# A change to a kernel

A Trainium2 kernel in raw Bass. Each change is traced through the code before it is run; then its result is given, and at the end why.

## The inputs

From the reference program:

~~~python
kernel_name = 'mk_vit_tower_d1_tok_img768_r4_2c705b'
~~~

The reference program's inputs, by name, type and shape:

~~~text
x: float32 [32, 3, 96, 96]
L0_tok_W1: float32 [768, 768]
L0_tok_b1: float32 [768]
L0_tok_W2: float32 [768, 192]
L0_tok_b2: float32 [192]
L0_attn_W_qkv: float32 [192, 4608]
L0_attn_b_qkv: float32 [4608]
L0_attn_W_proj: float32 [1536, 192]
L0_attn_b_proj: float32 [192]
L0_ffn_gate_weight: float32 [16, 192]
L0_ffn_Wg: float32 [16, 768, 192]
L0_ffn_Wu: float32 [16, 768, 192]
L0_ffn_Wd: float32 [16, 192, 768]
L0_ffn_Ws_g: float32 [384, 192]
L0_ffn_Ws_u: float32 [384, 192]
L0_ffn_Ws_d: float32 [192, 384]
~~~

## The kernel

This version passes the check below. Parts that the changes do not touch are left out, as marked.

~~~python
from contextlib import ExitStack
import concourse.bass as bass
import concourse.mybir as mybir
F32 = mybir.dt.float32
BF16 = mybir.dt.bfloat16
U32 = mybir.dt.uint32
ACT = mybir.ActivationFunctionType
ALU = mybir.AluOpType
AX = mybir.AxisListType
IMAGES, SEQ, D = 32, 36, 192
N = IMAGES * SEQ
PATCH = 16
IN_DIM = 3 * PATCH * PATCH
HID = 768
HEADS = 8
QKV = HEADS * D
E, F_EXP, TOP_K, F_SH = 16, 768, 2, 384
CAP = N * TOP_K // E
EPS = 1e-5
G = 288
NG = N // G
T = 96
NT = G // T
KI = IN_DIM // 128
KH = HID // 128
DM, DR = 128, D - 128
PAIR = 72
BP = 4
NB = G // 9 // BP
BW = BP * PAIR
NQK = 24
HC = CAP // 2
KF = F_EXP // 128
KS = F_SH // 128
ROUNDS = CAP // 8
LN_LINKS = 13
ds = bass.ds
def wait(eng, sem, value):
    if not isinstance(value, int) or value > 0:
        eng.wait_ge(sem, value)
class Chain:
    def __init__(self, eng, sem, start=0):
        self.eng, self.sem, self.n, self.off = eng, sem, start, 0
# ... lines 44 to 47 left out
    def loop(self, turn, per):
        self.n, self.per, self.off = 0, per, turn * per
    def end(self):
        assert self.n == self.per, (self.n, self.per)
def layer_norm(dve, link, src, ln, turn, s_var, s_std, xtok_free, s_xtok, spare):
    dve.memset(spare, 0.0)
    for t in range(NT):
        dve.bn_stats(ln["stats"][:, t, :], src(t)).then_inc(ln["s_stat"], 1)
    dve.wait_ge(ln["s_stat"], turn * NT + NT)
    dve.memset(spare, 0.0)
    for t in range(NT - 1):
        dve.bn_aggr(ln["mv"][:, t, :], ln["stats"][:, t, :])
    link(dve.bn_aggr(ln["mv"][:, NT - 1, :], ln["stats"][:, NT - 1, :]))
    ve, std, rs, rt = ln["ve"], ln["std"], ln["rs"], ln["rt"]
    dve.tensor_scalar(ve[:, :], ln["mv"][:, :, 1], EPS, None, ALU.add).then_inc(s_var, 1)
    dve.wait_ge(s_std, turn + 1)
    link(dve.reciprocal(rs[:, :], std[:, :]))
    link(dve.tensor_tensor(rt[:, :], rs[:, :], rs[:, :], ALU.mult))
    link(dve.tensor_tensor(rt[:, :], rt[:, :], ve[:, :], ALU.mult))
    link(dve.tensor_scalar(rt[:, :], rt[:, :], -0.5, 1.5, ALU.mult, ALU.add))
    link(dve.tensor_tensor(rs[:, :], rs[:, :], rt[:, :], ALU.mult))
    xtok_free()
    for t in range(NT):
        ins = dve.tensor_scalar(ln["xtok"][:, t, :], src(t), ln["mv"][:, t, 0:1], rs[:, t:t + 1],
                                ALU.subtract, ALU.mult)
        ins.then_inc(s_xtok, 1)
LN_LINKS = 6
def vit_moe_kernel(nc, xT, W1, b1, W2, b2, Wqk, bqk, Wv, bv, Wp, bp, blocks, gateT, Wgu, Wd, Wsgu, Wsd, out):
    with ExitStack() as ctx:
        def sb(name, shape, dt=F32):
            return ctx.enter_context(nc.sbuf_tensor(name, shape, dt))
        def sem(name):
            return ctx.enter_context(nc.semaphore(name))
        out_rows = out.rearrange("a b c -> (a b) c")
        v_dram = nc.dram_tensor("v_scratch", [N, QKV], F32, kind="Internal").ap()
        x3_dram = nc.dram_tensor("x3_scratch", [N, D], F32, kind="Internal").ap()
        ident = sb("ident", [128, 128])
        h_all = sb("h_all", [T, NG * NT, D])
        x2Tm = sb("x2Tm", [DM, N])
        x2Tr = sb("x2Tr", [DR, N])
        x3Tm = sb("x3Tm", [DM, N])
        x3Tr = sb("x3Tr", [DR, N])
# ... lines 90 to 94 left out
              "xtok": sb("xtok", [T, NT, D])}
        xtok, ve, std = ln["xtok"], ln["ve"], ln["std"]
        wqkm = sb("wqkm", [DM, NQK, 128])
        wqkr = sb("wqkr", [DR, NQK, 128])
        bqks = sb("bqks", [128, NQK])
# ... lines 100 to 103 left out
        B = [ctx.enter_context(nc.psum_tensor(f"bank{i}", [128, 512], F32)) for i in range(6)]
        ps67 = ctx.enter_context(nc.psum_tensor("bank67", [128, 1024], F32))
# ... lines 106 to 108 left out
        with ExitStack() as st:
            def sb(name, shape, dt=F32):
                return st.enter_context(nc.sbuf_tensor(name, shape, dt))
            def sem(name):
                return st.enter_context(nc.semaphore(name))
# ... lines 114 to 147 left out
            def _(sp):
                for g in range(NG):
                    sp.dma_start(xs[:, g, :, :], xT[g]).then_inc(s_x[g], 16)
                    if g == 0:
                        for m in range(KH):
                            sp.dma_start(w1[:, m, :, :], W1[m]).then_inc(s_w1[m], 16)
                        sp.dma_start(b1s[:, :], b1).then_inc(s_small, 16)
                        sp.dma_start(b2s[:, :], b2.partition_broadcast(T)).then_inc(s_small, 16)
                        sp.dma_start(bvs[:, :], bv.partition_broadcast(T)).then_inc(s_small, 16)
                        sp.dma_start(w2[:, :, :], W2).then_inc(s_w2v, 16)
                        sp.dma_start(wvm[:, :], Wv[0:DM, :]).then_inc(s_w2v, 16)
                        sp.dma_start(wvr[:, :], Wv[DM:D, :]).then_inc(s_w2v, 16)
                sp.dma_start(wqkm[:, :, :], Wqk[0:DM]).then_inc(s_watt, 16)
                sp.dma_start(wqkr[:, :, :], Wqk[DM:D]).then_inc(s_watt, 16)
                sp.dma_start(bqks[:, :], bqk).then_inc(s_watt, 16)
                sp.dma_start(wpm[:, :, :], Wp[0:DM]).then_inc(s_watt, 16)
                sp.dma_start(wpr[:, :, :], Wp[DM:D]).then_inc(s_watt, 16)
                sp.dma_start(bps[:, :], bp.partition_broadcast(T)).then_inc(s_watt, 16)
                sp.dma_start(blk[:, :], blocks).then_inc(s_watt, 16)
                with sp.Fori(0, NG) as g:
                    for t in range(NT):
                        sp.wait_ge(s_vsb, g * 9 + 3 * t + 3)
                        sp.dma_start(v_dram[ds(g * G + t * T, T), :], vtok[:, t, :]).then_inc(s_vout[t], 16)
                for t in range(NT):
                    sp.wait_ge(s_vout[t], 16 * NG)
                sp.wait_ge(s_watt, 7 * 16)
            @block.gpsimd
            def _(pool):
                pool.memset(pspare[:, :], 0.0)
                pool.memset(ident[:, :], 0.0).then_inc(s_id, 1)
                pool.wait_ge(s_id, 1)
                pool.affine_select(out=ident[:, :], in_=ident[:, :], compare_op=ALU.not_equal, fill=1.0, base=0,
                                   pattern=[[-1, 128]], channel_multiplier=1).then_inc(s_id, 1)
            @block.tensor
            def _(pe):
                def tok1(g):
                    for m in range(KH):
                        if isinstance(g, int) and g == 0:
                            pe.wait_ge(s_w1[m], 16)
                        wait(pe, s_hT, g * KH + m - 1)
                        for k in range(KI):
                            x = xs[:, ds(g, 1), k, :].rearrange("p a b -> p (a b)")
                            ins = pe.matmul(B[m % 2][:, 0:G], w1[:, m, k, :], x, start=(k == 0), stop=(k == KI - 1))
                        ins.then_inc(s_tok1, 1)
                def tok2(g):
                    pe.wait_ge(s_hT, g * KH + KH)
                    wait(pe, s_hsum, g)
                    for t in range(NT):
                        for k in range(KH):
                            ins = pe.matmul(tok_ps[:, t, :], hT[:, k, t * T:(t + 1) * T], w2[:, k, :],
                                            start=(k == 0), stop=(k == KH - 1))
                    ins.then_inc(s_tok2, 1)
                def turn_and_v(g):
                    pe.wait_ge(s_xtok, g * NT + NT)
                    wait(pe, s_x2a, g * 2)
                    wait(pe, s_x2d, g * 2)
                    for t in range(NT):
                        pe.transpose(B[2][:, t * T:(t + 1) * T], xtok[:, t, 0:DM], ident[0:T, 0:T])
                    for t in range(NT):
                        ins = pe.transpose(B[3][0:DR, t * T:(t + 1) * T], xtok[:, t, DM:D], ident[0:T, 0:T])
                    ins.then_inc(s_x2ps, 1)
                    pe.wait_ge(s_x2a, g * 2 + 1)
                    pe.wait_ge(s_x2d, g * 2 + 1)
                    for t in range(NT):
                        for c in range(3):
                            i = 3 * t + c
                            wait(pe, s_vsb, g * 9 + (i - 1 if i else 0))
                            o = B[4 + i % 2][0:T, :]
                            cs = slice(c * 512, (c + 1) * 512)
                            pe.matmul(o, x2gm[:, t * T:(t + 1) * T], wvm[:, cs], start=True, stop=False)
                            pe.matmul(o, x2gr[:, t * T:(t + 1) * T], wvr[:, cs],
                                      start=False, stop=True).then_inc(s_v, 1)
                pe.wait_ge(s_x[0], 16)
                tok1(0)
                pe.wait_ge(s_w2v, 48)
                pe.wait_ge(s_id, 2)
                for g in range(1, NG):
                    pe.wait_ge(s_x[g], 16)
                tok2(0)
                tok1(1)
                turn_and_v(0)
                with pe.Fori(1, NG - 1) as g:
                    tok2(g)
                    tok1(g + 1)
                    turn_and_v(g)
                tok2(NG - 1)
                turn_and_v(NG - 1)
            @block.scalar
            def _(act):
                def hidden(g, m):
                    act.wait_ge(s_tok1, g * KH + m + 1)
                    act.activation(hT[:, m, :], B[m % 2][:, 0:G], ACT.Relu, bias=b1s[:, m:m + 1]).then_inc(s_hT, 1)
                def root(g):
                    act.wait_ge(s_var, g + 1)
                    act.activation(std[:, :], ve[:, :], ACT.Sqrt).then_inc(s_std, 1)
                def turned(g):
                    act.wait_ge(s_x2ps, g + 1)
                    act.activation(x2gm[:, :], B[2][:, 0:G], ACT.Copy).then_inc(s_x2a, 1)
                    act.activation(x2Tm[:, ds(g * G, G)], B[2][:, 0:G], ACT.Copy).then_inc(s_x2a, 1)
                act.wait_ge(s_small, 48)
                for m in range(KH):
                    hidden(0, m)
                with act.Fori(0, NG - 1) as g:
                    hidden(g + 1, 0)
                    root(g)
                    for m in range(1, KH):
                        hidden(g + 1, m)
                    turned(g)
                root(NG - 1)
                turned(NG - 1)
            @block.vector
            def _(dve):
                link = Chain(dve, s_dve)
                dve.wait_ge(s_small, 48)
                def group(g):
                    link.loop(g, LN_LINKS + 1)
                    dve.wait_ge(s_tok2, g + 1)
                    dve.tensor_tensor(hsum[:, :, :], tok_ps, b2s[:, None, :].broadcast_to([T, NT, D]),
                                      ALU.add).then_inc(s_hsum, 1)
                    dve.wait_ge(s_hsum, g + 1)
                    link(dve.tensor_scalar(h_all[:, ds(g * NT, NT), :], hsum[:, :, :], 0.0, None, ALU.max))
                    def xtok_free():
                        wait(dve, s_x2ps, g)
                    layer_norm(dve, link, lambda t: h_all[:, ds(g * NT + t, 1), :].rearrange("p a d -> p (a d)"),
                               ln, g, s_var, s_std, xtok_free, s_xtok, spare)
                    dve.wait_ge(s_x2ps, g + 1)
                    dve.tensor_copy(x2gr[:, :], B[3][0:DR, 0:G]).then_inc(s_x2d, 1)
                    dve.tensor_copy(x2Tr[:, ds(g * G, G)], B[3][0:DR, 0:G]).then_inc(s_x2d, 1)
                    for t in range(NT):
                        wait(dve, s_vout[t], g * 16)
                        for c in range(3):
                            i = 3 * t + c
                            cs = slice(c * 512, (c + 1) * 512)
                            dve.wait_ge(s_v, g * 9 + i + 1)
                            dve.tensor_tensor(vtok[:, t, cs], B[4 + i % 2][0:T, :], bvs[:, cs],
                                              ALU.add).then_inc(s_vsb, 1)
                    link.end()
                group(0)
                with dve.Fori(1, NG) as g:
                    group(g)
        with ExitStack() as st:
            def sb(name, shape, dt=F32):
                return st.enter_context(nc.sbuf_tensor(name, shape, dt))
            def sem(name):
                return st.enter_context(nc.semaphore(name))
            qm = sb("qm", [DM, G, HEADS])
            qr = sb("qr", [DR, G, HEADS])
            km = sb("km", [DM, G, HEADS])
            kr = sb("kr", [DR, G, HEADS])
            vp = sb("vp", [PAIR, NB * BP, D])
            om = sb("om", [DM, G, HEADS])
            orr = sb("orr", [DR, G, HEADS])
            pr = sb("pr", [PAIR, 2, BP, PAIR])
            pt = sb("pt", [PAIR, 2, BW])
            mx = sb("mx", [PAIR, 2, BP])
            sm = sb("sm", [PAIR, 2, BP])
            ri = sb("ri", [PAIR, 2, BP])
            blkb = sb("blkb", [2, 2 * PAIR], BF16)
            s_blk = sem("s_blk")
            s_qk = sem("s_qk")
            s_qka = sem("s_qka")
            s_qkd = sem("s_qkd")
            s_vin = sem("s_vin")
            s_e = sem("s_e")
            s_max = sem("s_max")
            s_sub = sem("s_sub")
            s_exp = sem("s_exp")
            s_sum = sem("s_sum")
            s_rec = sem("s_rec")
            s_prob = sem("s_prob")
            s_at = sem("s_at")
            s_atsb = sem("s_atsb")
            s_o = sem("s_o")
            s_oa = sem("s_oa")
            s_od = sem("s_od")
            s_proj = sem("s_proj")
            s_hsum = sem("s_hsum2")
            s_var = sem("s_var2")
            s_std = sem("s_std2")
            s_xtok = sem("s_xtok2")
            s_x3out = sem("s_x3out")
            s_dve = sem("s_dve2")
            ln["s_stat"] = sem("s_stat2")
            block = st.enter_context(nc.Block())
            RING = NQK + 2
            HALF = RING // 2
            def items(g):
                return g * RING - 2 if not isinstance(g, int) or g > 0 else 0
            def halves(g):
                return g * HALF - 1 if not isinstance(g, int) or g > 0 else 0
            @block.sync
            def _(sp):
                def group(g):
                    wait(sp, s_o, g * NB)
                    sp.dma_start(vp[:, :, :], v_dram[ds(g * G, G), :].rearrange(
                        "(n t) (j d) -> (t j) n d", t=9, j=HEADS)).then_inc(s_vin, 16)
                    sp.wait_ge(s_xtok, g * NT + NT)
                    for t in range(NT):
                        sp.dma_start(x3_dram[ds(g * G + t * T, T), :], xtok[:, t, :]).then_inc(s_x3out, 16)
                group(0)
                with sp.Fori(1, NG) as g:
                    group(g)
                sp.wait_ge(s_x3out, 16 * NT * NG)
            @block.tensor
            def _(pe):
                def ring_free(g, i):
                    done = i // 2
                    if isinstance(g, int) and halves(g) + done == 0:
                        return
                    pe.wait_ge(s_qka if i % 2 == 0 else s_qkd, halves(g) + done)
                def x3_turn(g, at):
                    pe.wait_ge(s_xtok, g * NT + NT)
                    ring_free(g + 1, at)
                    ring_free(g + 1, at + 1)
                    for t in range(NT):
                        ins = pe.transpose(B[0][:, t * T:(t + 1) * T], xtok[:, t, 0:DM], ident[0:T, 0:T])
                    ins.then_inc(s_qk, 1)
                    for t in range(NT):
                        ins = pe.transpose(B[1][0:DR, t * T:(t + 1) * T], xtok[:, t, DM:D], ident[0:T, 0:T])
                    ins.then_inc(s_qk, 1)
                def scores(g, b):
                    if not isinstance(g, int) or g or b >= 2:
                        pe.wait_ge(s_sub, g * NB + b - 1)
                    for p in range(BP):
                        o = B[2 + b % 2][0:PAIR, p * PAIR:(p + 1) * PAIR]
                        ts = slice((b * BP + p) * 9, (b * BP + p + 1) * 9)
                        pe.matmul(o, blkb[:, 0:PAIR], blkb[:, PAIR:2 * PAIR], start=True, stop=False)
                        pe.matmul(o, qm[:, ts, :].rearrange("p t j -> p (t j)"),
                                  km[:, ts, :].rearrange("p t j -> p (t j)"), start=False, stop=False)
                        ins = pe.matmul(o, qr[:, ts, :].rearrange("p t j -> p (t j)"),
                                        kr[:, ts, :].rearrange("p t j -> p (t j)"), start=False, stop=True)
                    ins.then_inc(s_e, 1)
                def turn_probs(g, b):
                    pe.wait_ge(s_prob, g * NB + b + 1)
                    if not isinstance(g, int) or g or b >= 2:
                        pe.wait_ge(s_atsb, g * NB + b - 1)
                    for p in range(BP):
                        ins = pe.transpose(B[4 + b % 2][0:PAIR, p * PAIR:(p + 1) * PAIR], pr[:, b % 2, p, :],
                                           ident[0:PAIR, 0:PAIR])
                    ins.then_inc(s_at, 1)
                def weigh(g, b):
                    pe.wait_ge(s_atsb, g * NB + b + 1)
                    if not isinstance(g, int) or g or b:
                        pe.wait_ge(s_oa, g * NB + b)
                        pe.wait_ge(s_od, g * NB + b)
                    for p in range(BP):
                        cs = slice(p * PAIR, (p + 1) * PAIR)
                        pe.matmul(B[6][:, cs], vp[:, b * BP + p, 0:DM], pt[:, b % 2, cs], start=True, stop=True)
                        ins = pe.matmul(B[7][0:DR, cs], vp[:, b * BP + p, DM:D], pt[:, b % 2, cs],
                                        start=True, stop=True)
                    ins.then_inc(s_o, 1)
                def group(g):
                    first = isinstance(g, int)
                    for i in range(NQK):
                        ring_free(g, i)
                        pe.matmul(B[i % 2][:, 0:G], wqkm[:, i, :], x2Tm[:, ds(g * G, G)], start=True, stop=False)
                        pe.matmul(B[i % 2][:, 0:G], wqkr[:, i, :], x2Tr[:, ds(g * G, G)],
                                  start=False, stop=True).then_inc(s_qk, 1)
                    if not first:
                        x3_turn(g - 1, NQK)
                    pe.wait_ge(s_qka, halves(g) + NQK // 2)
                    pe.wait_ge(s_qkd, halves(g) + NQK // 2)
                    pe.wait_ge(s_vin, g * 16 + 16)
                    scores(g, 0)
                    scores(g, 1)
                    for b in range(NB + 1):
                        if b + 2 < NB:
                            scores(g, b + 2)
                        if b < NB:
                            turn_probs(g, b)
                        if b >= 1:
                            weigh(g, b - 1)
                    pe.wait_ge(s_oa, g * NB + NB)
                    pe.wait_ge(s_od, g * NB + NB)
                    for t in range(NT):
                        for j in range(HEADS):
                            pe.matmul(tok_ps[:, t, :], om[:, t * T:(t + 1) * T, j], wpm[:, j, :],
                                      start=(j == 0), stop=False)
                            ins = pe.matmul(tok_ps[:, t, :], orr[:, t * T:(t + 1) * T, j], wpr[:, j, :],
                                            start=False, stop=(j == HEADS - 1))
                    ins.then_inc(s_proj, 1)
                pe.wait_ge(s_watt, 7 * 16)
                pe.wait_ge(s_blk, 1)
# ... lines 431 to 435 left out
            def ring_item(eng, g, i, evac):
                eng.wait_ge(s_qk, items(g) + i + 1)
                m, r = (qm, qr) if i < NQK // 2 else (km, kr)
                p, w = (i % 12) // 3, i % 3
                wait(eng, s_e, g * NB)
                if w < 2:
                    return evac(m[:, :, 2 * p + w], B[i % 2][:, 0:G], bqks[:, i:i + 1])
                evac(r[:, :, 2 * p], B[i % 2][0:DR, 0:G], bqks[0:DR, i:i + 1])
                return evac(r[:, :, 2 * p + 1], B[i % 2][DR:128, 0:G], bqks[DR:128, i:i + 1])
            @block.scalar
            def _(act):
                def evac(o, i, bias):
                    return act.activation(o, i, ACT.Identity, bias=bias)
                def root(g):
                    act.wait_ge(s_var, g + 1)
                    act.activation(std[:, :], ve[:, :], ACT.Sqrt).then_inc(s_std, 1)
                def x3_main(g, at):
                    act.wait_ge(s_qk, items(g + 1) + at + 1)
                    act.activation(x3Tm[:, ds(g * G, G)], B[0][:, 0:G], ACT.Copy).then_inc(s_qka, 1)
                def group(g):
                    for i in range(0, NQK, 2):
                        ring_item(act, g, i, evac).then_inc(s_qka, 1)
                    if not isinstance(g, int):
                        x3_main(g - 1, NQK)
                    for s in range(NB + 2):
                        if s < NB:
                            act.wait_ge(s_sub, g * NB + s + 1)
                            act.activation(pr[:, s % 2, :, :], pr[:, s % 2, :, :], ACT.Exp).then_inc(s_exp, 1)
                        if 1 <= s <= NB:
                            b = s - 1
                            act.wait_ge(s_at, g * NB + b + 1)
                            if not isinstance(g, int) or b >= 2:
                                act.wait_ge(s_o, g * NB + b - 1)
                            act.activation(pt[:, b % 2, :], B[4 + b % 2][0:PAIR, 0:BW], ACT.Copy).then_inc(s_atsb, 1)
                        if s >= 2:
                            b = s - 2
                            act.wait_ge(s_o, g * NB + b + 1)
                            if not isinstance(g, int):
                                act.wait_ge(s_proj, g)
                            act.activation(om[:, b * 36:(b + 1) * 36, :].rearrange("p t j -> p (t j)"),
                                           B[6][:, 0:BW], ACT.Copy, scale=float(D) ** -0.5).then_inc(s_oa, 1)
                    root(g)
                group(0)
                with act.Fori(1, NG) as g:
                    group(g)
                x3_main(NG - 1, 0)
            @block.gpsimd
            def _(pool):
                with pool.Fori(0, NG) as g:
                    for b in range(NB):
                        pool.wait_ge(s_rec, g * NB + b + 1)
                        pool.tensor_tensor(pr[:, b % 2, :, :], pr[:, b % 2, :, :],
                                           ri[:, b % 2, :].unsqueeze(2).broadcast_to([PAIR, BP, PAIR]),
                                           ALU.mult).then_inc(s_prob, 1)
            @block.vector
            def _(dve):
                link = Chain(dve, s_dve)
                def evac(o, i, bias):
                    return dve.tensor_scalar(o, i, bias, None, ALU.add)
                def x3_rest(g, at):
                    dve.wait_ge(s_qk, items(g + 1) + at + 2)
                    dve.tensor_copy(x3Tr[:, ds(g * G, G)], B[1][0:DR, 0:G]).then_inc(s_qkd, 1)
                def group(g):
                    for i in range(1, NQK, 2):
                        ring_item(dve, g, i, evac).then_inc(s_qkd, 1)
                    if not isinstance(g, int):
                        x3_rest(g - 1, NQK)
                    for s in range(NB + 2):
                        if s < NB:
                            sc = B[2 + s % 2][0:PAIR, 0:BW].rearrange("p (n k) -> p n k", n=BP)
                            dve.wait_ge(s_e, g * NB + s + 1)
                            dve.tensor_reduce(mx[:, s % 2, :], sc, AX.X, ALU.max).then_inc(s_max, 1)
                            dve.wait_ge(s_max, g * NB + s + 1)
                            if not isinstance(g, int) or s >= 2:
                                dve.wait_ge(s_at, g * NB + s - 1)
                            dve.tensor_tensor(pr[:, s % 2, :, :], sc,
                                              mx[:, s % 2, :].unsqueeze(2).broadcast_to([PAIR, BP, PAIR]),
                                              ALU.subtract).then_inc(s_sub, 1)
                        if 1 <= s <= NB:
                            b = s - 1
                            dve.wait_ge(s_exp, g * NB + b + 1)
                            dve.tensor_reduce(sm[:, b % 2, :], pr[:, b % 2, :, :], AX.X, ALU.add).then_inc(s_sum, 1)
                            dve.wait_ge(s_sum, g * NB + b + 1)
                            if not isinstance(g, int) or b >= 2:
                                dve.wait_ge(s_prob, g * NB + b - 1)
                            dve.reciprocal(ri[:, b % 2, :], sm[:, b % 2, :]).then_inc(s_rec, 1)
                        if s >= 2:
                            b = s - 2
                            dve.wait_ge(s_o, g * NB + b + 1)
                            if not isinstance(g, int):
                                dve.wait_ge(s_proj, g)
                            dve.tensor_scalar(orr[:, b * 36:(b + 1) * 36, :].rearrange("p t j -> p (t j)"),
                                              B[7][0:DR, 0:BW], float(D) ** -0.5, None,
                                              ALU.mult).then_inc(s_od, 1)
                    link.loop(g, LN_LINKS + 1)
                    dve.wait_ge(s_proj, g + 1)
                    dve.tensor_tensor(hsum[:, :, :], tok_ps, bps[:, None, :].broadcast_to([T, NT, D]),
                                      ALU.add).then_inc(s_hsum, 1)
                    dve.wait_ge(s_hsum, g + 1)
                    hg = h_all[:, ds(g * NT, NT), :]
                    link(dve.tensor_tensor(hg, hg, hsum[:, :, :], ALU.add))
                    def xtok_free():
                        if not isinstance(g, int):
                            dve.wait_ge(s_qk, items(g) + RING)
                            dve.wait_ge(s_x3out, g * NT * 16)
                    layer_norm(dve, link, lambda t: h_all[:, ds(g * NT + t, 1), :].rearrange("p a d -> p (a d)"),
                               ln, g, s_var, s_std, xtok_free, s_xtok, spare)
                    link.end()
                dve.tensor_copy(blkb[:, :], blk[:, :]).then_inc(s_blk, 1)
                group(0)
                with dve.Fori(1, NG) as g:
                    group(g)
                x3_rest(NG - 1, 0)
        with ExitStack() as st:
            def sb(name, shape, dt=F32):
                return st.enter_context(nc.sbuf_tensor(name, shape, dt))
            def sem(name):
                return st.enter_context(nc.semaphore(name))
            gm = sb("gm", [DM, E])
# ... lines 555 to 562 left out
            sc = sb("sc", [E, N])
# ... lines 564 to 605 left out
            ITEMS = KF // 2
            @block.sync
            def _(sp):
                sp.dma_start(gm[:, :], gateT[0:DM, :]).then_inc(s_ws, 16)
                sp.dma_start(gr[:, :], gateT[DM:D, :]).then_inc(s_ws, 16)
                sp.dma_start(wsm[:, :], Wsgu[0:DM, :]).then_inc(s_ws, 16)
                sp.dma_start(wsr[:, :], Wsgu[DM:D, :]).then_inc(s_ws, 16)
                sp.dma_start(wsd[:, :, :], Wsd).then_inc(s_ws, 16)
                def load(e, u):
                    sp.dma_start(wgm[u][:, :], Wgu[ds(e, 1), 0:DM, :].rearrange("a p f -> (a p) f")).then_inc(s_we[u], 16)
                    sp.dma_start(wgr[u][:, :], Wgu[ds(e, 1), DM:D, :].rearrange("a p f -> (a p) f")).then_inc(s_we[u], 16)
                    sp.dma_start(wd[u][:, :, :], Wd[ds(e, 1)].rearrange("a p k d -> (a p) k d")).then_inc(s_we[u], 16)
                load(0, 0)
                load(1, 1)
                with sp.Fori(0, NG) as g:
                    sp.wait_ge(s_ysh, g + 1)
                    for t in range(NT):
                        sp.dma_start(out_rows[ds(g * G + t * T, T), :], ysh[:, t, :]).then_inc(s_init, 16)
                with sp.Fori(1, E // 2) as i:
                    for u in range(2):
                        sp.wait_ge(s_y, 2 * i + u - 1)
                        load(2 * i + u, u)
            @block.tensor
            def _(pe):
# ... lines 630 to 664 left out
                def expert(i, u):
# ... lines 666 to 677 left out
                    for n in range(ITEMS):
                        r = (ITEMS * u + n) % 2
                        wait(pe, s_act, e * ITEMS + (n - 1 if n else 0))
                        for w in range(2):
                            for m in range(2):
# ... lines 683 to 687 left out
                    pe.wait_ge(s_act, e * ITEMS + ITEMS)
                    pe.wait_ge(s_ys, 2 * e - 2) if not isinstance(e, int) or e >= 2 else None
                    for h in range(2):
                        for k in range(KF):
# ... lines 692 to 700 left out
            def _(act):
                act.wait_ge(s_rps, 1)
                for c in range(3):
                    act.activation(sc[:, c * 384:(c + 1) * 384], B[5 + c][0:E, 0:384], ACT.Sigmoid).then_inc(s_sc, 1)
                def shared(g):
                    for m in range(KS):
                        i = g * KS + m
                        act.wait_ge(s_sg, i + 1)
                        wait(act, s_sa, i)
                        act.activation(sgate[:, 0, :], B[0][:, 0:G], ACT.Silu)
                        act.activation(sup[:, 0, :], B[1][:, 0:G], ACT.Copy).then_inc(s_sga, 1)
                    act.wait_ge(s_sd, g + 1)
                    wait(act, s_init, g * NT * 16)
                    wait(act, s_ysh, g)
                    for t in range(NT):
                        act.activation(ysh[:, t, :], B[2 + t][0:T, 0:D], ACT.Copy).then_inc(s_sda, 1)
                shared(0)
                with act.Fori(1, NG) as g:
                    shared(g)
                def expert(i, u):
                    e = 2 * i + u
                    act.wait_ge(s_xgt, e + 1)
                    act.activation(xgm[u][:, :], B[5][:, 0:CAP], ACT.Copy).then_inc(s_xga, 1)
                    for n in range(ITEMS):
                        r = (ITEMS * u + n) % 2
                        act.wait_ge(s_gu, e * ITEMS + n + 1)
                        act.activation(sl[:, r, :, :], B[r][:, 0:2 * CAP].rearrange("p (m c) -> p m c", m=2),
                                       ACT.Silu).then_inc(s_silu, 1)
                with act.Fori(0, E // 2) as i:
                    expert(i, 0)
                    expert(i, 1)
            @block.gpsimd
            def _(pool):
                def shared(g):
                    for m in range(KS):
                        pool.wait_ge(s_sga, g * KS + m + 1)
                        wait(pool, s_sd, g)
                        pool.tensor_tensor(sa[:, m, :], sgate[:, 0, :], sup[:, 0, :], ALU.mult).then_inc(s_sa, 1)
                    pool.wait_ge(s_sda, g * NT + NT)
                    pool.tensor_tensor(ysh[:, :, :], ysh[:, :, :], h_all[:, ds(g * NT, NT), :],
                                       ALU.add).then_inc(s_ysh, 1)
                shared(0)
                with pool.Fori(1, NG) as g:
                    shared(g)
                pool.wait_ge(s_idx, 2)
                def carry_wait(n):
                    wait(pool, s_carry, n)
                    pool.tensor_tensor(pspare[:, 0:1], pspare[:, 1:2], pspare[:, 1:2], ALU.mult).then_inc(s_carry, 1)
                def gather(e, i, u):
                    pool.wait_ge(s_xgt, e - 1) if not isinstance(e, int) or e >= 2 else None
                    pool.tensor_copy(idc[:, u, :], idx[:, :, ds(e, 1)].rearrange("p h a -> p (h a)")).then_inc(s_idc, 1)
                    pool.wait_ge(s_idc, e + 1)
                    carry_wait(2 * e - 1)
                    for h in range(2):
                        pool.indirect_dma_start(xg[u][:, h, :], None, x3_dram,
                                                bass.IndirectOffsetOnAxis(ap=idc[:, u, h:h + 1], axis=0)
                                                ).then_inc(s_gath[u], 16)
                def scatter(e, u, n):
                    pool.wait_ge(s_ys, 2 * e + 2)
                    wait(pool, s_scat, e * 32)
                    carry_wait(n)
                    for h in range(2):
                        pool.indirect_dma_start(out_rows, bass.IndirectOffsetOnAxis(ap=idc[:, u, h:h + 1], axis=0),
                                                ys[u][:, h, :], None, compute_op=ALU.add).then_inc(s_scat, 16)
                pool.wait_ge(s_init, NG * NT * 16)
                gather(0, 0, 0)
                gather(1, 0, 1)
                def turn(i):
                    for u in range(2):
                        scatter(2 * i + u, u, 4 * i + 2 * u + 2)
                        pool.wait_ge(s_scat, (2 * i + u) * 32 + 32)
                        gather(2 * i + 2 + u, i + 1, u)
                turn(0)
                with pool.Fori(1, E // 2 - 1) as i:
                    turn(i)
                scatter(E - 2, 0, 2 * E - 2)
                scatter(E - 1, 1, 2 * E - 1)
                pool.wait_ge(s_scat, E * 32)
            @block.vector
            def _(dve):
                dve.wait_ge(s_sc, 3)
                for r in range(ROUNDS):
                    rs8 = slice(8 * r, 8 * r + 8)
                    dve.max(tops[:, rs8], sc[:, :]).then_inc(s_top, 1)
                    dve.wait_ge(s_top, 3 * r + 1)
                    dve.max_index(topi[:, rs8], tops[:, rs8], sc[:, :]).then_inc(s_top, 1)
                    dve.wait_ge(s_top, 3 * r + 2)
                    dve.match_replace(sc[:, :], tops[:, rs8], sc[:, :], -1.0).then_inc(s_top, 1)
                    dve.wait_ge(s_top, 3 * r + 3)
                dve.tensor_copy(topf[:, :], topi[:, :]).then_inc(s_top, 1)
                dve.wait_ge(s_topT, 1)
                dve.tensor_copy(idx[:, :, :], B[5][0:HC, 0:2 * E].rearrange("p (h e) -> p h e", h=2)).then_inc(s_idx, 1)
                dve.tensor_copy(scr[:, :, :], B[5][0:HC, 2 * E:4 * E].rearrange("p (h e) -> p h e", h=2)).then_inc(s_idx, 1)
                dve.wait_ge(s_idx, 2)
                def expert(i, u):
                    e = 2 * i + u
                    dve.wait_ge(s_xgt, e + 1)
                    dve.tensor_copy(xgr[u][:, :], B[4][0:DR, 0:CAP]).then_inc(s_xgd, 1)
                    for n in range(ITEMS):
                        r = (ITEMS * u + n) % 2
                        dve.wait_ge(s_silu, e * ITEMS + n + 1)
                        dve.tensor_tensor(aT[u][:, 2 * n:2 * n + 2, :],
                                          B[2 + r][:, 0:2 * CAP].rearrange("p (m c) -> p m c", m=2),
                                          sl[:, r, :, :], ALU.mult).then_inc(s_act, 1)
                    dve.wait_ge(s_y, e + 1)
                    dve.wait_ge(s_scat, 32 * (e - 1)) if not isinstance(e, int) or e >= 2 else None
                    for h in range(2):
                        dve.tensor_scalar(ys[u][:, h, :], B[6 + u][0:HC, h * 256:h * 256 + D],
                                          scr[:, h, ds(e, 1)], None, ALU.mult).then_inc(s_ys, 1)
                expert(0, 0)
                expert(0, 1)
                with dve.Fori(1, E // 2) as i:
                    expert(i, 0)
                    expert(i, 1)
def kernel(**inputs):
# ... lines 816 to 851 left out
    for name, v in arrays.items():
        v = _np.ascontiguousarray(v)
        feed[f"in_{name}"] = v
        args.append(nc.dram_tensor(f"in_{name}", v.shape, _mybir.dt.from_np(v.dtype), kind="ExternalInput").ap())
    args.append(nc.dram_tensor("out_0", (IMAGES, SEQ, D), _mybir.dt.float32, kind="ExternalOutput").ap())
# ... lines 857 to 860 left out
~~~

## The check

Each version is built for the chip and then run in the instruction-level simulator with its race detector on. The run must end, and the outputs must be finite and agree with the reference within bounds. A version can fail by a data race, a semaphore race, a deadlock, NaN or inf, wrong values, a read of memory that it has not written, or a refusal by the build. The simulator fills memory that was never written with NaN and refuses most reads of bytes that still belong to an earlier tile. The race detector takes semaphore waits and drains, with what follows from them, as order. Queue order serves between TensorE's matmuls and transposes, except in the row-tile case below; on another engine it does not order a compute instruction's write after an earlier compute instruction's read, whatever the distance. It also counts as data races, when nothing orders them, two engines on one PSUM bank and 32-partition quadrant, reads included; two matmuls from different row tiles of one tiling mode into one bank and quadrant; and two Pool instructions in which different Q7 cores both read or both write the same 16 partitions, the cores being counted from each operand's start partition. A wait on an engine's compute instruction covers its earlier compute instructions. Most reads of SBUF or PSUM bytes last written under another tensor's name are refused, padding included.

## Change 1, to the kernel above

~~~diff
--- before.py
+++ after.py
@@ -72,6 +72,13 @@
                                 ALU.subtract, ALU.mult)
         ins.then_inc(s_xtok, 1)
 LN_LINKS = 6
+OWNER = "AAAAAAAADADDADDADDADDADD" + "AD"
+RING = len(OWNER)
+RING_BANKS = [0, 1, 4, 5]
+SCORE_BANKS = [2, 3, 0, 1]
+AHEAD = 3
+def owned(who, i):
+    return OWNER[:i].count(who)
 def vit_moe_kernel(nc, xT, W1, b1, W2, b2, Wqk, bqk, Wv, bv, Wp, bp, blocks, gateT, Wgu, Wd, Wsgu, Wsd, out):
     with ExitStack() as ctx:
         def sb(name, shape, dt=F32):
@@ -297,11 +304,11 @@
             vp = sb("vp", [PAIR, NB * BP, D])
             om = sb("om", [DM, G, HEADS])
             orr = sb("orr", [DR, G, HEADS])
-            pr = sb("pr", [PAIR, 2, BP, PAIR])
+            pr = sb("pr", [PAIR, 4, BP, PAIR])
             pt = sb("pt", [PAIR, 2, BW])
-            mx = sb("mx", [PAIR, 2, BP])
-            sm = sb("sm", [PAIR, 2, BP])
-            ri = sb("ri", [PAIR, 2, BP])
+            mx = sb("mx", [PAIR, 4, BP])
+            sm = sb("sm", [PAIR, 4, BP])
+            ri = sb("ri", [PAIR, 4, BP])
             blkb = sb("blkb", [2, 2 * PAIR], BF16)
             s_blk = sem("s_blk")
             s_qk = sem("s_qk")
@@ -319,7 +326,6 @@
             s_atsb = sem("s_atsb")
             s_o = sem("s_o")
             s_oa = sem("s_oa")
-            s_od = sem("s_od")
             s_proj = sem("s_proj")
             s_hsum = sem("s_hsum2")
             s_var = sem("s_var2")
@@ -329,12 +335,13 @@
             s_dve = sem("s_dve2")
             ln["s_stat"] = sem("s_stat2")
             block = st.enter_context(nc.Block())
-            RING = NQK + 2
-            HALF = RING // 2
             def items(g):
                 return g * RING - 2 if not isinstance(g, int) or g > 0 else 0
-            def halves(g):
-                return g * HALF - 1 if not isinstance(g, int) or g > 0 else 0
+            def evacuated(who, g, i):
+                before = g * owned(who, RING) - 1 if not isinstance(g, int) or g > 0 else 0
+                return before + owned(who, i)
+            def bank(i):
+                return B[RING_BANKS[i % 4]]
             @block.sync
             def _(sp):
                 def group(g):
@@ -351,25 +358,24 @@
             @block.tensor
             def _(pe):
                 def ring_free(g, i):
-                    done = i // 2
-                    if isinstance(g, int) and halves(g) + done == 0:
-                        return
-                    pe.wait_ge(s_qka if i % 2 == 0 else s_qkd, halves(g) + done)
+                    if i >= 4:
+                        who = OWNER[i - 4]
+                        pe.wait_ge(s_qka if who == "A" else s_qkd, evacuated(who, g, i - 3))
                 def x3_turn(g, at):
                     pe.wait_ge(s_xtok, g * NT + NT)
                     ring_free(g + 1, at)
                     ring_free(g + 1, at + 1)
                     for t in range(NT):
-                        ins = pe.transpose(B[0][:, t * T:(t + 1) * T], xtok[:, t, 0:DM], ident[0:T, 0:T])
+                        ins = pe.transpose(bank(at)[:, t * T:(t + 1) * T], xtok[:, t, 0:DM], ident[0:T, 0:T])
                     ins.then_inc(s_qk, 1)
                     for t in range(NT):
-                        ins = pe.transpose(B[1][0:DR, t * T:(t + 1) * T], xtok[:, t, DM:D], ident[0:T, 0:T])
+                        ins = pe.transpose(bank(at + 1)[0:DR, t * T:(t + 1) * T], xtok[:, t, DM:D], ident[0:T, 0:T])
                     ins.then_inc(s_qk, 1)
                 def scores(g, b):
-                    if not isinstance(g, int) or g or b >= 2:
-                        pe.wait_ge(s_sub, g * NB + b - 1)
+                    if b >= 4:
+                        pe.wait_ge(s_sub, g * NB + b - 3)
                     for p in range(BP):
-                        o = B[2 + b % 2][0:PAIR, p * PAIR:(p + 1) * PAIR]
+                        o = B[SCORE_BANKS[b % 4]][0:PAIR, p * PAIR:(p + 1) * PAIR]
                         ts = slice((b * BP + p) * 9, (b * BP + p + 1) * 9)
                         pe.matmul(o, blkb[:, 0:PAIR], blkb[:, PAIR:2 * PAIR], start=True, stop=False)
                         pe.matmul(o, qm[:, ts, :].rearrange("p t j -> p (t j)"),
@@ -382,14 +388,13 @@
                     if not isinstance(g, int) or g or b >= 2:
                         pe.wait_ge(s_atsb, g * NB + b - 1)
                     for p in range(BP):
-                        ins = pe.transpose(B[4 + b % 2][0:PAIR, p * PAIR:(p + 1) * PAIR], pr[:, b % 2, p, :],
+                        ins = pe.transpose(B[4 + b % 2][0:PAIR, p * PAIR:(p + 1) * PAIR], pr[:, b % 4, p, :],
                                            ident[0:PAIR, 0:PAIR])
                     ins.then_inc(s_at, 1)
                 def weigh(g, b):
                     pe.wait_ge(s_atsb, g * NB + b + 1)
                     if not isinstance(g, int) or g or b:
                         pe.wait_ge(s_oa, g * NB + b)
-                        pe.wait_ge(s_od, g * NB + b)
                     for p in range(BP):
                         cs = slice(p * PAIR, (p + 1) * PAIR)
                         pe.matmul(B[6][:, cs], vp[:, b * BP + p, 0:DM], pt[:, b % 2, cs], start=True, stop=True)
@@ -400,25 +405,25 @@
                     first = isinstance(g, int)
                     for i in range(NQK):
                         ring_free(g, i)
-                        pe.matmul(B[i % 2][:, 0:G], wqkm[:, i, :], x2Tm[:, ds(g * G, G)], start=True, stop=False)
-                        pe.matmul(B[i % 2][:, 0:G], wqkr[:, i, :], x2Tr[:, ds(g * G, G)],
+                        pe.matmul(bank(i)[:, 0:G], wqkm[:, i, :], x2Tm[:, ds(g * G, G)], start=True, stop=False)
+                        pe.matmul(bank(i)[:, 0:G], wqkr[:, i, :], x2Tr[:, ds(g * G, G)],
                                   start=False, stop=True).then_inc(s_qk, 1)
                     if not first:
                         x3_turn(g - 1, NQK)
-                    pe.wait_ge(s_qka, halves(g) + NQK // 2)
-                    pe.wait_ge(s_qkd, halves(g) + NQK // 2)
+                    last = NQK if first else RING
+                    pe.wait_ge(s_qka, evacuated("A", g, last))
+                    pe.wait_ge(s_qkd, evacuated("D", g, last))
                     pe.wait_ge(s_vin, g * 16 + 16)
-                    scores(g, 0)
-                    scores(g, 1)
+                    for b in range(AHEAD):
+                        scores(g, b)
                     for b in range(NB + 1):
-                        if b + 2 < NB:
-                            scores(g, b + 2)
+                        if b + AHEAD < NB:
+                            scores(g, b + AHEAD)
                         if b < NB:
                             turn_probs(g, b)
                         if b >= 1:
                             weigh(g, b - 1)
                     pe.wait_ge(s_oa, g * NB + NB)
-                    pe.wait_ge(s_od, g * NB + NB)
                     for t in range(NT):
                         for j in range(HEADS):
                             pe.matmul(tok_ps[:, t, :], om[:, t * T:(t + 1) * T, j], wpm[:, j, :],
@@ -439,9 +444,9 @@
                 p, w = (i % 12) // 3, i % 3
                 wait(eng, s_e, g * NB)
                 if w < 2:
-                    return evac(m[:, :, 2 * p + w], B[i % 2][:, 0:G], bqks[:, i:i + 1])
-                evac(r[:, :, 2 * p], B[i % 2][0:DR, 0:G], bqks[0:DR, i:i + 1])
-                return evac(r[:, :, 2 * p + 1], B[i % 2][DR:128, 0:G], bqks[DR:128, i:i + 1])
+                    return evac(m[:, :, 2 * p + w], bank(i)[:, 0:G], bqks[:, i:i + 1])
+                evac(r[:, :, 2 * p], bank(i)[0:DR, 0:G], bqks[0:DR, i:i + 1])
+                return evac(r[:, :, 2 * p + 1], bank(i)[DR:128, 0:G], bqks[DR:128, i:i + 1])
             @block.scalar
             def _(act):
                 def evac(o, i, bias):
@@ -451,16 +456,19 @@
                     act.activation(std[:, :], ve[:, :], ACT.Sqrt).then_inc(s_std, 1)
                 def x3_main(g, at):
                     act.wait_ge(s_qk, items(g + 1) + at + 1)
-                    act.activation(x3Tm[:, ds(g * G, G)], B[0][:, 0:G], ACT.Copy).then_inc(s_qka, 1)
+                    act.activation(x3Tm[:, ds(g * G, G)], bank(at)[:, 0:G], ACT.Copy).then_inc(s_qka, 1)
                 def group(g):
-                    for i in range(0, NQK, 2):
-                        ring_item(act, g, i, evac).then_inc(s_qka, 1)
+                    for i in range(NQK):
+                        if OWNER[i] == "A":
+                            ring_item(act, g, i, evac).then_inc(s_qka, 1)
+                        if i == 3 and not isinstance(g, int):
+                            root(g - 1)
                     if not isinstance(g, int):
                         x3_main(g - 1, NQK)
                     for s in range(NB + 2):
                         if s < NB:
                             act.wait_ge(s_sub, g * NB + s + 1)
-                            act.activation(pr[:, s % 2, :, :], pr[:, s % 2, :, :], ACT.Exp).then_inc(s_exp, 1)
+                            act.activation(pr[:, s % 4, :, :], pr[:, s % 4, :, :], ACT.Exp).then_inc(s_exp, 1)
                         if 1 <= s <= NB:
                             b = s - 1
                             act.wait_ge(s_at, g * NB + b + 1)
@@ -473,19 +481,21 @@
                             if not isinstance(g, int):
                                 act.wait_ge(s_proj, g)
                             act.activation(om[:, b * 36:(b + 1) * 36, :].rearrange("p t j -> p (t j)"),
-                                           B[6][:, 0:BW], ACT.Copy, scale=float(D) ** -0.5).then_inc(s_oa, 1)
-                    root(g)
+                                           B[6][:, 0:BW], ACT.Copy, scale=float(D) ** -0.5)
+                            act.activation(orr[:, b * 36:(b + 1) * 36, :].rearrange("p t j -> p (t j)"),
+                                           B[7][0:DR, 0:BW], ACT.Copy, scale=float(D) ** -0.5).then_inc(s_oa, 1)
                 group(0)
                 with act.Fori(1, NG) as g:
                     group(g)
+                root(NG - 1)
                 x3_main(NG - 1, 0)
             @block.gpsimd
             def _(pool):
                 with pool.Fori(0, NG) as g:
                     for b in range(NB):
                         pool.wait_ge(s_rec, g * NB + b + 1)
-                        pool.tensor_tensor(pr[:, b % 2, :, :], pr[:, b % 2, :, :],
-                                           ri[:, b % 2, :].unsqueeze(2).broadcast_to([PAIR, BP, PAIR]),
+                        pool.tensor_tensor(pr[:, b % 4, :, :], pr[:, b % 4, :, :],
+                                           ri[:, b % 4, :].unsqueeze(2).broadcast_to([PAIR, BP, PAIR]),
                                            ALU.mult).then_inc(s_prob, 1)
             @block.vector
             def _(dve):
@@ -494,39 +504,8 @@
                     return dve.tensor_scalar(o, i, bias, None, ALU.add)
                 def x3_rest(g, at):
                     dve.wait_ge(s_qk, items(g + 1) + at + 2)
-                    dve.tensor_copy(x3Tr[:, ds(g * G, G)], B[1][0:DR, 0:G]).then_inc(s_qkd, 1)
-                def group(g):
-                    for i in range(1, NQK, 2):
-                        ring_item(dve, g, i, evac).then_inc(s_qkd, 1)
-                    if not isinstance(g, int):
-                        x3_rest(g - 1, NQK)
-                    for s in range(NB + 2):
-                        if s < NB:
-                            sc = B[2 + s % 2][0:PAIR, 0:BW].rearrange("p (n k) -> p n k", n=BP)
-                            dve.wait_ge(s_e, g * NB + s + 1)
-                            dve.tensor_reduce(mx[:, s % 2, :], sc, AX.X, ALU.max).then_inc(s_max, 1)
-                            dve.wait_ge(s_max, g * NB + s + 1)
-                            if not isinstance(g, int) or s >= 2:
-                                dve.wait_ge(s_at, g * NB + s - 1)
-                            dve.tensor_tensor(pr[:, s % 2, :, :], sc,
-                                              mx[:, s % 2, :].unsqueeze(2).broadcast_to([PAIR, BP, PAIR]),
-                                              ALU.subtract).then_inc(s_sub, 1)
-                        if 1 <= s <= NB:
-                            b = s - 1
-                            dve.wait_ge(s_exp, g * NB + b + 1)
-                            dve.tensor_reduce(sm[:, b % 2, :], pr[:, b % 2, :, :], AX.X, ALU.add).then_inc(s_sum, 1)
-                            dve.wait_ge(s_sum, g * NB + b + 1)
-                            if not isinstance(g, int) or b >= 2:
-                                dve.wait_ge(s_prob, g * NB + b - 1)
-                            dve.reciprocal(ri[:, b % 2, :], sm[:, b % 2, :]).then_inc(s_rec, 1)
-                        if s >= 2:
-                            b = s - 2
-                            dve.wait_ge(s_o, g * NB + b + 1)
-                            if not isinstance(g, int):
-                                dve.wait_ge(s_proj, g)
-                            dve.tensor_scalar(orr[:, b * 36:(b + 1) * 36, :].rearrange("p t j -> p (t j)"),
-                                              B[7][0:DR, 0:BW], float(D) ** -0.5, None,
-                                              ALU.mult).then_inc(s_od, 1)
+                    dve.tensor_copy(x3Tr[:, ds(g * G, G)], bank(at + 1)[0:DR, 0:G]).then_inc(s_qkd, 1)
+                def close(g):
                     link.loop(g, LN_LINKS + 1)
                     dve.wait_ge(s_proj, g + 1)
                     dve.tensor_tensor(hsum[:, :, :], tok_ps, bps[:, None, :].broadcast_to([T, NT, D]),
@@ -535,16 +514,45 @@
                     hg = h_all[:, ds(g * NT, NT), :]
                     link(dve.tensor_tensor(hg, hg, hsum[:, :, :], ALU.add))
                     def xtok_free():
-                        if not isinstance(g, int):
+                        if not isinstance(g, int) or g > 0:
                             dve.wait_ge(s_qk, items(g) + RING)
                             dve.wait_ge(s_x3out, g * NT * 16)
                     layer_norm(dve, link, lambda t: h_all[:, ds(g * NT + t, 1), :].rearrange("p a d -> p (a d)"),
                                ln, g, s_var, s_std, xtok_free, s_xtok, spare)
                     link.end()
+                def group(g):
+                    for i in range(NQK):
+                        if OWNER[i] == "D":
+                            ring_item(dve, g, i, evac).then_inc(s_qkd, 1)
+                    if not isinstance(g, int) or g > 0:
+                        x3_rest(g - 1, NQK)
+                    for s in range(NB + 1):
+                        if s < NB:
+                            sc = B[SCORE_BANKS[s % 4]][0:PAIR, 0:BW].rearrange("p (n k) -> p n k", n=BP)
+                            dve.wait_ge(s_e, g * NB + s + 1)
+                            dve.tensor_reduce(mx[:, s % 4, :], sc, AX.X, ALU.max).then_inc(s_max, 1)
+                            dve.wait_ge(s_max, g * NB + s + 1)
+                            if not isinstance(g, int) or g > 0 or s >= 4:
+                                dve.wait_ge(s_at, g * NB + s - 3)
+                            dve.tensor_tensor(pr[:, s % 4, :, :], sc,
+                                              mx[:, s % 4, :].unsqueeze(2).broadcast_to([PAIR, BP, PAIR]),
+                                              ALU.subtract).then_inc(s_sub, 1)
+                        if s >= 1:
+                            b = s - 1
+                            dve.wait_ge(s_exp, g * NB + b + 1)
+                            dve.tensor_reduce(sm[:, b % 4, :], pr[:, b % 4, :, :], AX.X, ALU.add).then_inc(s_sum, 1)
+                            dve.wait_ge(s_sum, g * NB + b + 1)
+                            if not isinstance(g, int) or g > 0 or b >= 4:
+                                dve.wait_ge(s_prob, g * NB + b - 3)
+                            dve.reciprocal(ri[:, b % 4, :], sm[:, b % 4, :]).then_inc(s_rec, 1)
                 dve.tensor_copy(blkb[:, :], blk[:, :]).then_inc(s_blk, 1)
                 group(0)
-                with dve.Fori(1, NG) as g:
+                close(0)
+                group(1)
+                with dve.Fori(2, NG) as g:
+                    close(g - 1)
                     group(g)
+                close(NG - 1)
                 x3_rest(NG - 1, 0)
         with ExitStack() as st:
             def sb(name, shape, dt=F32):
~~~

### Trace

1. Hunks in order.
 - Globals `OWNER`, `RING`, `RING_BANKS`, `SCORE_BANKS`, `AHEAD`, `owned`.
 - `pr`, `mx`, `sm`, `ri` go from 2 to 4 slots; `s_od` is removed; `evacuated` and `bank` replace `halves`.
 - PE: `ring_free`, `x3_turn` banks, `scores` on four banks, `turn_probs` slot `b % 4`, `weigh` without `s_od`, a changed wait before scores, and three scores ahead.
 - `ring_item` reads `bank(i)`.
 - ACT: ring share by owner, `root(g - 1)` after item 3, slots `s % 4`, and `orr` evacuated from B[7].
 - Pool: slots `b % 4`.
 - DVE: the group tail becomes `close`, run before the next `group`; group 1 is unrolled; the `orr` evacuation is gone.

2. Do the counts agree? `OWNER` has 8 A, then DADDADDADDADDADD (5 A, 11 D), then AD: 26 characters, 14 A and 12 D. Group 0 evacuates 24 items, 13 A and 11 D. `evacuated("A", 1, 0)` = 13 and `evacuated("D", 1, 0)` = 11, matching. After group g ACT stands at 13+14g = g*14-1+14, and DVE at 11+12g = g*12-1+12. `items(1)` = 24. With `last = NQK if first else RING`, group 0 asks for 13 and 11, and group 1 for 27 and 23. All are reachable.

3. Can PE overwrite an unread ring bank? Item 4 reuses bank 0 and waits for A at `evacuated("A", g, 1)`, item 0 done. Item 12 reuses item 8's bank; `OWNER[8]` is D, and the count is one D. Item 24 in bank 0 follows item 20 (D), count through 20; item 25 follows item 21 (A). Each wait names the engine that read the bank. In group 0 every such value is at least 1.

4. Items 0 to 3 no longer wait in `ring_free`. Banks 0 and 1 last held scores 2, 3, 6, 7 and banks 4 and 5 held turned probabilities. PE closes the preceding group with `pe.wait_ge(s_oa, g * NB + NB)`, NB = 8. The last oa on ACT follows every `s_atsb` copy in ACT's order, and ACT waited every `s_sub`. So DVE's score reads and ACT's bank 4/5 reads precede it. The final `x3_turn`, whose call falls in left-out lines, is expected at 0 because `x3_main(NG - 1, 0)` is; banks 0 and 1 then are covered by the same wait.

5. Scores: b = 0, 1, 2 go to banks 2, 3, 0 with no wait, b = 3 to bank 1. Banks 0 and 1 had ring or x3 data; the two `evacuated(..., last)` waits close that, x3 included. Banks 2 and 3 were read in the last group and are closed by step 4. Score 4 reuses bank 2 after `s_sub` ≥ g*8+1; score 7 reuses bank 1 after g*8+4, which is sub 3. `turn_probs` 0 and 1 write banks 4 and 5 only after all ring evacuation. DVE in banks 0 to 3 and ACT in 4 to 7 never share a bank at this stage.

6. Do four `pr` slots hold? Sub s writes slot s%4 after `s_at` ≥ g*8+s-3, the transpose of s-4. Group 0, s = 4: count 1. Group 1, s = 0: count 5, which is index 4, also slot 0. The exponential, the sum and Pool's product of the old slot precede that transpose by `s_exp`, `s_rec`, `s_prob`.

7. DVE queue order does not order a write after an earlier read, so `mx` and `sm` need waits. `mx[s%4]`: the old read is sub s-4; DVE has since waited `s_exp` for s-4. `sm[b%4]`: the sum is written before the `s_prob` wait, and the old read is reciprocal b-4. At step s = b+1 DVE already waited `s_at` of index b-3, which follows reciprocal b-3. For b = 7 there is no sub at s = 8, but s = 7 waited index 4, after reciprocal 4, and 3 is needed. For b = 0 of group 1, `close(0)` waited `s_proj` after everything. `ri[b%4]` is freed by `s_prob` count b-3, Pool's product b-4. Closed.

8. `orr` on ACT: ACT waits `s_o`, and `s_proj` ≥ g from group 1, before both writes. The increment sits on the second; a wait on it covers the first. PE's projection and the next `weigh` need only `s_oa`. DVE's `orr` evacuation of B[7] is gone. A Copy with scale from PSUM to SBUF on 64 partitions is legal for ScalarE. No printed use of `s_od` remains.

9. `tok_ps` is defined in left-out lines; with banks 0 to 5 busy it should lie in bank67. DVE reads it in `close(g-1)`. The next writes there are `weigh(g, 0)`, which waits `s_atsb`, fed by `s_at`, `s_prob`, and `s_rec` from DVE's group g, after `close(g-1)`. Without `s_od` the order still holds by that chain. If `tok_ps` itself is what is rewritten, the projection comes later still.

10. Deadlock between `root` and `close`? `close(0)` waits `s_proj` 1, issues `s_var`, and waits `s_std`. ACT does `root(0)` in group 1 after items 0 to 3, for which `ring_free` waits for nothing. PE items 4 to 7 need ACT items 0 to 3 only; items 8 to 11 need ACT 4 to 7 after the root. Item 12 needs DVE, by then past `close(0)`. `xtok_free` in `close(g)` asks `items(g) + RING`, the x3 turn issued inside group g, already run. SP waits `s_xtok` and frees `s_x3out` independently. `x3_turn(g - 1, NQK)` needs xtok from `close(g-1)`, before DVE's ring share. Roots run as 0, 1, 2 in the loop and 3 after it; closes as 0, 1, 2, 3. No cycle.

11. The attention pipeline: at PE trip b, `scores(b+3)` needs sub b-1; DVE sub s needs transpose s-4. Trip 0: score 3, then prob 0, which needs reciprocal 0 after sub 1. Sub 4 needs transpose 0. Trip 4: score 7 needs sub 3. Trips 5 to 7 issue no score. ACT step s does exp s before copy s-1 and oa s-2; `weigh(b-1)` at trip b needs copy b-1 and oa b-2, ACT steps b and b. It moves to the last trip.

12. Layer-norm state: `stats`, `mv`, `rs`, `hsum`, `std`. The next `close` comes after `x3_rest`, whose `s_qk` wait follows PE's `s_xtok` wait, so xtok's reads of `mv` and `rs` are done. `root(g)` rewrites `std` only after `s_var`, past the linked reciprocal. `link.loop` gets 7 links: one plus six. With g = 1 as an integer, `g > 0` guards keep `x3_rest` and the waits; `close(NG - 1)` keeps `xtok_free`.

13. New bytes are about 2.4 KiB per partition, small. Every slot is written by DVE before ACT or Pool reads it. Each semaphore still has one incrementing engine, except DMA ones unchanged.

14. Nothing was found open. The riskiest access is PE's unwaited items 0 to 3 into banks 0, 1, 4, 5, closed by the group-ending `s_oa` wait; the `sm` reuse comes next, closed by `s_at`. The remaining doubt is the left-out PE tail and the `tok_ps` layout. The forecast is a pass.

Verdict before the run: it passes the check (chance of passing: 88 in 100).

### Result

The version passed the check.

## Why change 1 passed

A near version failed with a data race:

~~~text
RaceCondition: Single-core race (core 0)
WRITE(xtok) without proper synchronization with prior op READ(xtok) that updates s_x3out to 112, but this WRITE only waited on s_x3out >= 96. The prior op is SDMA packets on HWDGE queue of SP (qSPDynamicHW) engines 0,1,2,3,4,5,6,7,8,9,10,11,12,13,14,15 (#44 on engine 0).
Prior Instruction I-820 :  SP DMACopy out=[dt.float32@x3_scratch_set:R[SP_tmp_818][[192, 96], [1, 192]], R64[SP_bcreg1_lo:SP_bcreg1_hi]] in=[dt.float32@xtok_set:[[576, 96], [1, 192]], R64[SP_bcreg1_lo:SP_bcreg1_hi]] queue=qSPDynamicHW mode=Copy oob_is_err=True cce_op=AluOpType.bypass single_packet=False ant_dge_precooked=True  update:S[s_x3out]+=16
[cut]
~~~

From that version to this one:

~~~diff
--- before.py
+++ after.py
@@ -515,5 +515,5 @@
                     link(dve.tensor_tensor(hg, hg, hsum[:, :, :], ALU.add))
                     def xtok_free():
-                        if not isinstance(g, int):
+                        if not isinstance(g, int) or g > 0:
                             dve.wait_ge(s_qk, items(g) + RING)
                             dve.wait_ge(s_x3out, g * NT * 16)
@@ -525,5 +525,5 @@
                         if OWNER[i] == "D":
                             ring_item(dve, g, i, evac).then_inc(s_qkd, 1)
-                    if not isinstance(g, int):
+                    if not isinstance(g, int) or g > 0:
                         x3_rest(g - 1, NQK)
                     for s in range(NB + 1):
@@ -533,5 +533,5 @@
                             dve.tensor_reduce(mx[:, s % 4, :], sc, AX.X, ALU.max).then_inc(s_max, 1)
                             dve.wait_ge(s_max, g * NB + s + 1)
-                            if not isinstance(g, int) or s >= 4:
+                            if not isinstance(g, int) or g > 0 or s >= 4:
                                 dve.wait_ge(s_at, g * NB + s - 3)
                             dve.tensor_tensor(pr[:, s % 4, :, :], sc,
@@ -543,10 +543,12 @@
                             dve.tensor_reduce(sm[:, b % 4, :], pr[:, b % 4, :, :], AX.X, ALU.add).then_inc(s_sum, 1)
                             dve.wait_ge(s_sum, g * NB + b + 1)
-                            if not isinstance(g, int) or b >= 4:
+                            if not isinstance(g, int) or g > 0 or b >= 4:
                                 dve.wait_ge(s_prob, g * NB + b - 3)
                             dve.reciprocal(ri[:, b % 4, :], sm[:, b % 4, :]).then_inc(s_rec, 1)
                 dve.tensor_copy(blkb[:, :], blk[:, :]).then_inc(s_blk, 1)
                 group(0)
-                with dve.Fori(1, NG) as g:
+                close(0)
+                group(1)
+                with dve.Fori(2, NG) as g:
                     close(g - 1)
                     group(g)
~~~

The easiest place to break was reuse of `xtok`: layer norm overwrites it while SP's DMAs may still be copying it to `x3_dram`. Moving the tail into `close` makes the last call `close(NG - 1)`, where `g` is the Python integer 3. Under the near version's guard `if not isinstance(g, int):`, that call skipped both waits in `xtok_free`.

The message fits. With NT = 3, group 2's DMAs raise `s_x3out` to 112, 128 and 144. The near version's last `s_x3out` wait was the looped close of group 2: 2 * 3 * 16 = 96. The message reports a READ updating to 112 and a WRITE that waited for 96. The writer is not printed; it is likely the final close's first `xtok` write.

In the passing version `if not isinstance(g, int) or g > 0:` keeps both waits. For g = 3 they are `s_qk` >= 76 + 26 = 102, covering group 2's turn, and `s_x3out` >= 144, all nine DMAs issued so far. The same `g > 0` keeps `x3_rest` and the `s_at` and `s_prob` waits in the newly unrolled `group(1)`.

The deciding rule comes from the message and the DMA page: an engine may overwrite a DMA's source only once the DMA is known complete, here by a wait for its full completion count.

On a chip. No chip run of this version is shown, and a pass in the simulator leaves that open.

The trace in hindsight. The deciding words are in step 12: "`close(NG - 1)` keeps `xtok_free`". They name the right guard, but without the values 102 and 144, and step 14 ranks the unwaited ring items as riskiest instead.

Step 7 is false in "s = 7 waited index 4, after reciprocal 4". The wait is `g * NB + 7 - 3`, a count of g*8+4, so transpose index 3. That is exactly the reciprocal needed, with no spare one.

Step 9 rested on a guess that `tok_ps` lies in bank67, and step 4 on an unprinted PE tail. The pass shows no reported fault there but does not reveal the layout.

To carry over. When a loop tail moves so that the last trip is called with a Python integer, re-evaluate every `isinstance(g, int)` guard for that value, and count the DMAs still reading the reused buffer.
